# A change to a kernel

A Trainium2 kernel in raw Bass. Each change is traced through the code before it is run; then its result is given, and at the end why.

## The inputs

From the reference program:

~~~python
kernel_name = 'mk_sandwich_d1_jaxref_r2_2f6a4d'
~~~

The reference program's inputs, by name, type and shape:

~~~text
L0_attn_x: float32 [8, 1024, 512]
L0_attn_A: float32 [128, 128]
L0_attn_B_w: float32 [128, 512]
L0_attn_B_b: float32 [128]
L0_attn_C_w: float32 [512, 128]
L0_attn_C_b: float32 [512]
L0_attn_D_w: float32 [512, 512]
L0_attn_D_b: float32 [512]
L0_attn_s_w1: float32 [256, 512]
L0_attn_s_b1: float32 [256]
L0_attn_s_w2: float32 [128, 256]
L0_attn_s_b2: float32 [128]
L0_attn_g_w: float32 [512, 512]
L0_attn_g_b: float32 [512]
L0_ffn_Ws1: float32 [512, 256]
L0_ffn_Ws2: float32 [256, 512]
L0_ffn_W1: float32 [8, 512, 256]
L0_ffn_W2: float32 [8, 256, 512]
L0_ffn_Wr: float32 [512, 8]
~~~

## The kernel

This version passes the check below. Parts that the changes do not touch are left out, as marked.

~~~python
from contextlib import ExitStack
import concourse.bass as bass
from concourse import mybir
ALU = mybir.AluOpType
ACT = mybir.ActivationFunctionType
AX = mybir.AxisListType
F32 = mybir.dt.float32
F32R = mybir.dt.float32r
I32 = mybir.dt.int32
P = 128
EPS = 1e-5
ROUTE_GAP = 16.5
def build(nc, x, xt, A, AT, BwT, Bb, CwT, Cb, DwT, Db, s1T, s1b, s2T, s2b, gwT, gb, Ws1, Ws2, W1, W2, Wr, eye, out):
    NB, T, D = x.shape
    NS = A.shape[0]
    NE, _, FH = W1.shape
    KD = D // P
    KF = FH // P
    L = T // P
    MS = 4
    NM = L // MS
    assert NS == P and D == 512 and FH == 256 and L == 8 and T == P * L
    x_v = x.rearrange("b (c j) d -> b c j d", j=L)
    out_v = out.rearrange("b (c j) d -> b c j d", j=L)
    x1_dram = nc.dram_tensor("x1_scratch", [NB, T, D], F32).ap()
    stat_dram = nc.dram_tensor("ln1_scratch", [NB, NM, P, 2 * MS], F32).ap()
    x1_v = x1_dram.rearrange("b (c j) d -> b c j d", j=L)
    with ExitStack() as ctx:
        def sb(name, shape, dt=F32):
            return ctx.enter_context(nc.sbuf_tensor(name, shape, dt))
        def sem(name):
            return ctx.enter_context(nc.semaphore(name))
        def pair(name, cols):
            return sb(name + "_hi", [P, cols], F32R), sb(name + "_lo", [P, cols], F32R)
# ... lines 35 to 43 left out
        d_bias = sb("d_bias", [1, D])
        xin = sb("xin", [P, L, D])
        xres = sb("xres", [P, L, D])
        work = sb("work", [P, L, D])
        xT_hi = sb("xT_hi", [P, L, KD, P], F32R)
# ... lines 49 to 54 left out
        h2_lo = sb("h2_lo", [P, KF, MS * P], F32R)
        hf = sb("hf", [P, 2, MS * P])
        sg = sb("sg", [P, MS * P])
        u = sb("u", [P, L, P])
# ... lines 59 to 61 left out
        POW = [1, 2, 3, 4, 5, 6, 7, 8, 16, 32, 64, 128, 256, 512]
# ... lines 63 to 85 left out
        TR = [ctx.enter_context(nc.psum_tensor(f"TR{i}", [P, 512], F32)) for i in range(2)]
        TM = [ctx.enter_context(nc.psum_tensor(f"TM{i}", [P, 512], F32)) for i in range(3)]
        FM = [ctx.enter_context(nc.psum_tensor(f"FM{i}", [P, 512], F32)) for i in range(2)]
        SC = ctx.enter_context(nc.psum_tensor("SC", [P, 512], F32))
        BODY = dict(g_done=L, scan_done=15, y_done=L, t_done=L, w1_done=NM * KF, w2_done=L,
# ... lines 91 to 98 left out
        PREP = dict(ft_done=L, h_done=NM * KF, b_done=NM, s_done=NM,
# ... lines 100 to 102 left out
        S = {n: sem(n) for n in (*BODY, *PREP)}
# ... lines 104 to 117 left out
        EDGE = {n: sem("routed_" + n) for n in (
            "x_in", "o_ok", "o_st", "w_in0", "w_in1", "w_free", "ws_in", "var", "rs", "xn", "tr", "xt", "lg", "d", "e",
            "pr", "h", "hr", "hr1", "y", "acc")}
        def body_at(name, b, i=0):
            k = BODY[name]
            return b * k + (k if k == 16 else i + 1)
        def prep_at(name, n, i=0):
            k = PREP[name]
            return n * k + (k if k == 16 else i + 1)
        xres_f = xres[:, :, :].rearrange("p a b -> p (a b)")
        work_f = work[:, :, :].rearrange("p a b -> p (a b)")
        PA = u[:, L - 2, :]
        PP = [u[:, L - 1, :], carry[:, 1:P + 1]]
# ... lines 131 to 137 left out
        FIRST = {"s1": hf[:, 1, 0:FH], "b": hf[:, 1, FH:FH + NS], "g": w_first[:, 0:D], "d": w_first[:, D:2 * D]}
        BIAS_ROWS = {"gb": sg[0:1, :], "Cb": u[0:1, 0:MS, :].rearrange("p a b -> p (a b)"), "Db": d_bias[:, :]}
        LESS_FIRST = {n: i + 1 for i, n in enumerate(["s1", "b", "g", "d"])}
        def kt(ap, n):
            return ap.rearrange("p (k n) -> p k n", n=n)
        PARTS = {"s1": s1_w, "b": b_w, "s2": s2_w, "g": g_w, "d": d_w,
                 "c": c_w, "f1": f1_w, "f2": f2_w}
        PARTS = {n: (hi[:, :], lo[:, :]) for n, (hi, lo) in PARTS.items()}
        HI = {n: i + 1 for i, n in enumerate(PARTS)}
        LO_DVE = {n: i + 1 for i, n in enumerate(["s1", "b", "s2", "g", "d"])}
        LO_POOL = {n: i + 1 for i, n in enumerate(["constants", "c", "f1", "f2"])}
        def lo_of(name):
            return (lo_dve, LO_DVE[name]) if name in LO_DVE else (lo_pool, LO_POOL[name])
        def low_part(eng, name):
            eng.wait_ge(hi_ok, HI[name])
            return eng.tensor_tensor(PARTS[name][1], raw[name], PARTS[name][0].bitcast(F32), ALU.subtract)
        at = {k: apt[:, i, :] for i, k in enumerate(POW)}
        idx = {k: i for i, k in enumerate(POW)}
        POWERS = []
# ... lines 157 to 166 left out
        FIRST_BANKS = [*TM, *TR]
        LAST_BANKS = dict(zip(range(MS, L), (TM[0], TM[1], *TR)))
        def z_bank(rep, j):
            return LAST_BANKS[j] if rep == NB else tm_bank(f"z{j}")
        def first_bank(j):
            return FIRST_BANKS[j % len(FIRST_BANKS)]
        TM_RING = (3, ["g0", "g1", "g2", "z4", "z5", "g3", "z6", "z7", "y0", "g4", "y1", "g5", "y2", "g6", "y3", "g7",
                       "y4", "y5", "y6", "y7", "z0", "z1", "z2", "z3"])
        FM_RING = (2, ["w10", "w11", "h00", "h01", "b0", "s0", "w00", "w01", "h10", "h11", "b1", "s1"])
        TR_RING = (2, ["t0", "t1", "t2", "t3", "t4", "t5", "t6", "t7"])
        HF_RING = (2, ["w10", "w11", "h00", "h01", "w00", "w01", "h10", "h11"])
        for size, order in (TM_RING, FM_RING, TR_RING, HF_RING):
            assert len(order) % size == 0
        TAIL = {"w10", "w11", "z4", "z5", "z6", "z7"}
        PREPS = {"h", "b", "s"}
        def shift(name):
            return -1 if name in TAIL else 1 if name[0] in PREPS else 0
        def slot(ring, name):
            size, order = ring
            return order.index(name) % size
        def before(ring, name, rep):
            size, order = ring
            i, back = order.index(name), 0
            while True:
                i -= size
                if i < 0:
                    i, back = i + len(order), back - 1
                    if rep + back < -1:
                        return None, 0
                if 0 <= rep + back + shift(order[i]) < NB:
                    return order[i], back
        def tm_bank(name):
            return TM[slot(TM_RING, name)]
        def fm_bank(name):
            return FM[slot(FM_RING, name)]
        def tr_bank(name):
            return TR[slot(TR_RING, name)]
        def hf_row(name):
            return hf[:, slot(HF_RING, name), :]
        def wait_free(eng, ring, name, b, rep, freed):
            prev, back = before(ring, name, rep)
            if prev is None:
                return
            batch_of = b + (back + shift(prev))
            item = int(prev[1]) if len(prev) == 2 else KF * int(prev[1]) + int(prev[2])
            sem_name = freed[prev[0]]
            at = prep_at if sem_name in PREP else body_at
            eng.wait_ge(S[sem_name], at(sem_name, batch_of, item))
        TM_FREED = {"g": "gate_ok", "y": "v_ok", "z": "zn_ok"}
        FM_FREED = {"w": "sq_ok", "h": "h1_ok", "b": "u_ok", "s": "s_ok"}
        TR_FREED = {"t": "t_lo"}
        HF_FREED = {"w": "h2lo_ok", "h": "h1lo_ok"}
        NT = NB * L
# ... lines 220 to 224 left out
        q_lg, q_mx, q_pr = q_small[:, 8:16], q_small[:, 16:24], q_small[:, 24:24 + NE]
        q_wr = xres[:, 0, 0:KD * NE].rearrange("p (k n) -> p k n", n=NE)
        def rows(t, i):
            return t[:, i:i + 2, :].rearrange("p a b -> p (a b)")
        q_w1 = [rows(xin, 0).rearrange("p (k n) -> p k n", n=FH), rows(xin, 4).rearrange("p (k n) -> p k n", n=FH)]
        q_w2 = [rows(xin, 2).rearrange("p (k n) -> p k n", n=D), rows(xin, 6).rearrange("p (k n) -> p k n", n=D)]
        q_s1 = rows(xres, 2).rearrange("p (k n) -> p k n", n=FH)
        q_s2 = rows(xres, 4).rearrange("p (k n) -> p k n", n=D)
        x1_t = x1_dram.rearrange("b t d -> (b t) d")
        out_t = out.rearrange("b t d -> (b t) d")
        def take(eng, name, n=1):
            eng.wait_ge(EDGE[name], n)
            eng.sem_inc(EDGE[name], -n)
        def h2_free(eng, i, rep, m):
            if m:
                eng.wait_ge(S["w2_done"], body_at("w2_done", i, m * MS - 1))
            elif rep > 0:
                eng.wait_ge(S["w2_done"], body_at("w2_done", i - 1, L - 1))
        def if_routed(eng):
            eng.wait_ge(flag_ok, 1)
            return eng.If(eng.value_load(flag_i[0:1, 0:1], min_val=0, max_val=1) > 0)
        block = ctx.enter_context(nc.Block())
        @block.sync
        def _(eng):
            def load(name, src, n):
                eng.dma_start(raw[name] if name in ("c", "r") else kt(raw[name], n), src).then_inc(w_ld[name], 16)
            def tiles(w):
                return w.rearrange("(k p) n -> p k n", p=P)
            def load_x(b, m):
                js = slice(m * MS, (m + 1) * MS)
                eng.dma_start(xin[:, js, :], x_v[b][:, js, :]).then_inc(S[f"xin_ld{m}"], 16)
            load_x(0, 0)
            eng.dma_start(PA, A).then_inc(w_ld["a"], 16)
            eng.dma_start(at[1], AT).then_inc(w_ld["a"], 16)
            eng.dma_start(ident[:, :], eye).then_inc(w_ld["a"], 16)
            def load_first(name, src):
                eng.dma_start(FIRST[name], src[0, :].partition_broadcast(P)).then_inc(w_ld[name], 16)
# ... lines 262 to 281 left out
            def store_out(b, h):
                js = slice(2 * h, 2 * h + 2)
                eng.wait_ge(S["out_ok"], body_at("out_ok", b, 2 * h + 1))
                eng.dma_start(out_v[b][:, js, :], work[:, js, :]).then_inc(S[f"out_st{h}"], 16)
            def load_next_x(n, m):
                eng.wait_ge(S["ft_lo"], prep_at("ft_lo", n - 1, m * MS + MS - 1))
                load_x(n, m)
            def norm_rows(b, m):
                js = slice(m * MS, (m + 1) * MS)
                eng.wait_ge(S["l1_rs"], prep_at("l1_rs", b + 1, m))
                eng.dma_start(stat_dram[b + 1][m], mv1[:, js, :].rearrange("p j s -> p (j s)")).then_inc(S[f"st_wr{m}"], 16)
                eng.dma_start(xin[:, js, :], xt[b + 1][:, js, :, :].rearrange("p j k c -> p j (k c)"))\
                   .then_inc(S[f"xt_ld{m}"], 16)
                eng.wait_ge(S[f"st_wr{m}"], body_at(f"st_wr{m}", b))
                if m:
                    eng.wait_ge(S["rows_ok"], body_at("rows_ok", b, m - 1))
                eng.dma_start(rows_in[:, :, :].rearrange("p c s -> p (c s)"),
                              stat_dram[b + 1][m].rearrange("c s -> (c s)").partition_broadcast(P))\
                   .then_inc(S[f"rows_ld{m}"], 16)
            def one_pass(b, rep):
# ... lines 302 to 304 left out
                for m in range(NM):
                    js = slice(m * MS, (m + 1) * MS)
                    if rep > 0:
# ... lines 308 to 311 left out
                        eng.wait_ge(S["out_ok"], body_at("out_ok", b - 1, m * MS + MS - 1))
                    eng.dma_start(xres[:, js, :], x_v[b][:, js, :]).then_inc(S[f"xres_ld{m}"], 16)
                    if rep + 1 < NB:
                        norm_rows(b, m)
                for m in range(NM):
# ... lines 317 to 319 left out
                    eng.wait_ge(S["x1_ok"], body_at("x1_ok", b, m * MS + MS - 1))
                    eng.dma_start(x1_v[b][:, js, :], xres[:, js, :]).then_inc(S[f"x1_st{m}"], 16)
                store_out(b, 0)
                store_out(b, 1)
# ... lines 324 to 359 left out
        def _(eng):
            def mm3(ps, lhs, rhs, first, last):
                eng.matmul(ps, lhs[0], rhs[0], start=first, stop=False)
                eng.matmul(ps, lhs[0], rhs[1], start=False, stop=False)
                return eng.matmul(ps, lhs[1], rhs[0], start=False, stop=last)
            def power(i):
                if i == 0:
                    eng.wait_ge(w_ld["a"], 3 * 16)
                else:
                    eng.wait_ge(pw_cp, i)
                _, lhsT, rhs = POWERS[i]
                eng.matmul(SC[:, 0:P], lhsT, rhs, start=True, stop=True).then_inc(pw_mm, 1)
            def weights(name):
                eng.wait_ge(hi_ok, HI[name])
                eng.wait_ge(*lo_of(name))
# ... lines 375 to 393 left out
            def G(b, rep, j, steps={}):
                if rep == 0 and j == 0:
                    weights("g")
                wait_free(eng, TM_RING, f"g{j}", b, rep, TM_FREED)
                ps = tm_bank(f"g{j}")[:, :]
                for k in range(KD):
                    m = mm3(ps, (xT_hi[:, j, k, :], xT_lo[:, j, k, :]),
                            [w[:, k * D:(k + 1) * D] for w in g_w], k == 0, k == KD - 1)
                    if k == KD - 1:
                        m.then_inc(S["g_done"], 1)
                    if k in steps:
                        scan_step(b, rep, steps[k])
            def Y(b, rep, j):
                if rep == 0 and j == 0:
                    weights("d")
                    weights("c")
                wait_free(eng, TM_RING, f"y{j}", b, rep, TM_FREED)
                ps = tm_bank(f"y{j}")[:, :]
                for k in range(KD):
                    mm3(ps, (xT_hi[:, j, k, :], xT_lo[:, j, k, :]),
                        [w[:, k * D:(k + 1) * D] for w in d_w], k == 0, False)
                eng.wait_ge(S["hs_lo_ok"], body_at("hs_lo_ok", b, j))
                mm3(ps, (hs_hi[:, j % 2, :], hs_lo[:, j % 2, :]), [w[:, :] for w in c_w], False, True)\
                    .then_inc(S["y_done"], 1)
            def transposes(bank, src):
                for k in range(KD):
                    m = eng.transpose(bank[:, k * P:(k + 1) * P], src[:, k * P:(k + 1) * P], ident[:, :])
                return m
            def T(b, rep, j):
                wait_free(eng, TR_RING, f"t{j}", b, rep, TR_FREED)
                eng.wait_ge(S["xn2_ok"], body_at("xn2_ok", b, j))
                transposes(tr_bank(f"t{j}"), work[:, j, :]).then_inc(S["t_done"], 1)
            def FT(b, rep, j):
                if j >= len(FIRST_BANKS):
                    eng.wait_ge(S["ft_lo"], prep_at("ft_lo", 0, j - len(FIRST_BANKS)))
                eng.wait_ge(S["xn_ok"], prep_at("xn_ok", 0, j))
                transposes(first_bank(j), xin[:, j, :]).then_inc(S["ft_done"], 1)
            def W1f(b, rep, m, f, steps={}):
                name = f"w{m}{f}"
# ... lines 433 to 446 left out
            def router_gap():
                eng.wait_ge(gap_ok, 1)
                eng.wait_ge(S["scan_ok"], body_at("scan_ok", NB - 1, BODY["scan_ok"] - 1))
                for k in range(KD):
                    m = eng.matmul(SC[:, P:P + NE * NE], ones,
                                   wr_gap[:, k, :, :].rearrange("p a b -> p (a b)"), start=(k == 0), stop=(k == KD - 1))
                m.then_inc(gap_sum, 1)
# ... lines 454 to 482 left out
            def B(b, rep, m):
                js = slice(m * MS, (m + 1) * MS)
                if rep < 0 and m == 0:
                    weights("b")
                wait_free(eng, FM_RING, f"b{m}", b, rep, FM_FREED)
                for k in range(KD):
                    r = mm3(fm_bank(f"b{m}")[:, :], [w[:, k * NS:(k + 1) * NS] for w in b_w],
                            (xT_hi[:, js, k, :], xT_lo[:, js, k, :]), k == 0, k == KD - 1)
                r.then_inc(S["b_done"], 1)
# ... lines 492 to 669 left out
            def routed_ffn(w1, w2):
                for f in range(KF):
                    for k in range(KD):
                        r = eng.matmul(TM[0][:, f * P:(f + 1) * P], w1[:, k, f * P:(f + 1) * P], q_xT[:, k, :],
                                       start=(k == 0), stop=(k == KD - 1))
                r.then_inc(EDGE["h"], 1)
                take(eng, "hr")
                for f in range(KF):
                    r = eng.matmul(TM[1][:, :], q_h[1][:, f, :], w2[:, f, :], start=(f == 0), stop=(f == KF - 1))
                r.then_inc(EDGE["y"], 1)
                take(eng, "acc")
# ... lines 681 to 697 left out
        def _(eng):
            def high_part(name):
                if name in LESS_FIRST:
                    eng.wait_ge(less_first, LESS_FIRST[name])
                else:
                    eng.wait_ge(w_ld[name], 16)
                eng.activation(PARTS[name][0], raw[name], ACT.Copy).then_inc(hi_ok, 1)
            def copy_power(i):
                eng.wait_ge(pw_mm, i + 1)
                eng.activation(POWERS[i][0], SC[:, 0:P], ACT.Copy).then_inc(pw_cp, 1)
            def gate(b, rep, j):
                eng.wait_ge(S["g_done"], body_at("g_done", b, j))
                if j % 2 == 0 and rep > 0:
                    eng.wait_ge(S[f"out_st{j // 2}"], body_at(f"out_st{j // 2}", b - 1))
                elif rep == 0 and j in (0, 2, 3, 4):
                    eng.wait_ge(*lo_of({0: "s1", 2: "b", 3: "c", 4: "f1"}[j]))
                    if j == 4:
                        eng.wait_ge(*lo_of("f2"))
                eng.activation(work[:, j, :], tm_bank(f"g{j}")[:, :], ACT.Sigmoid).then_inc(S["gate_ok"], 1)
            def hs(b, rep, j):
                if j < L - 1:
                    eng.wait_ge(S["scan_ok"], body_at("scan_ok", b, 8 + j))
                if j >= 2:
                    eng.wait_ge(S["y_done"], body_at("y_done", b, j - 2))
                src = u[:, j, :] if j < L - 1 else carry[:, 1:P + 1]
                eng.activation(hs_hi[:, j % 2, :], src, ACT.Copy).then_inc(S["hs_hi_ok"], 1)
            def t_hi(b, rep, j):
                eng.wait_ge(S["t_done"], body_at("t_done", b, j))
                if j == 0 and rep > 0:
                    eng.wait_ge(S["w1_done"], body_at("w1_done", b - 1, KF * NM - 1))
                elif j % MS == 0 and j:
                    eng.wait_ge(S["w1_done"], body_at("w1_done", b, KF * (j // MS) - 1))
                eng.activation(x2T_hi[:, j % MS, :, :], tr_bank(f"t{j}")[:, :].rearrange("p (k n) -> p k n", n=P),
                               ACT.Copy).then_inc(S["t_hi"], 1)
            def x1_norm(b, rep, j):
                eng.wait_ge(S["x1_nm"], body_at("x1_nm", b, j))
                eng.activation(work[:, j, :], xres[:, j, :], ACT.Identity, bias=nmx[:, j:j + 1], scale=rsx[:, j:j + 1])\
                   .then_inc(S["xn2_ok"], 1)
            def rows_apart(b, rep, m):
                eng.wait_ge(S[f"rows_ld{m}"], body_at(f"rows_ld{m}", b))
                eng.activation(norm_row[:, m, :, :], rows_in[:, :, :].rearrange("p c s -> p s c"), ACT.Copy)\
                   .then_inc(S["rows_ok"], 1)
            def ones_in(b, rep, m):
                eng.wait_ge(S["scaled"], body_at("scaled", b, 2 * m + 1))
                row = xin[0:1, m * MS:(m + 1) * MS, 0:P]
                eng.activation(row, row, ACT.Identity, bias=one[0:1, :], scale=0.0).then_inc(S["ones_ok"], 1)
            def ft_hi(b, rep, j):
                if rep < 0:
                    eng.wait_ge(S["ft_done"], prep_at("ft_done", 0, j))
                    src = first_bank(j)[:, :]
                else:
                    if j % MS == 0:
                        eng.wait_ge(S["ones_ok"], body_at("ones_ok", b, j // MS))
                    eng.wait_ge(S["y_done"], body_at("y_done", b, j))
                    src = xin[:, j, :]
                eng.activation(xT_hi[:, j, :, :], src.rearrange("p (k n) -> p k n", n=P), ACT.Copy)\
                   .then_inc(S["ft_hi"], 1)
            def hidden(b, rep, m, f):
                name = f"w{m}{f}"
                i = b + shift(name)
                eng.wait_ge(S["w1_done"], body_at("w1_done", i, KF * m + f))
                wait_free(eng, HF_RING, name, b, rep, HF_FREED)
                eng.activation(hf_row(name), fm_bank(name)[:, :], ACT.Relu).then_inc(S["relu_ok"], 1)
                eng.wait_ge(S["relu_ok"], body_at("relu_ok", i, KF * m + f))
                h2_free(eng, i, rep, m)
                eng.activation(h2_hi[:, f, :], hf_row(name), ACT.Square).then_inc(S["h2hi_ok"], 1)
            def sig(b, rep, m, f):
                name = f"h{m}{f}"
                eng.wait_ge(S["h_done"], prep_at("h_done", b + 1, KF * m + f))
                if rep < 0 and (m, f) == (0, 0):
                    eng.wait_ge(w_ld["small"], 3 * 16)
                elif rep < 0 and (m, f) == (0, 1):
                    eng.wait_ge(less_first, LESS_FIRST["b"])
                wait_free(eng, HF_RING, name, b, rep, HF_FREED)
                eng.activation(hf_row(name), fm_bank(name)[:, :], ACT.Sigmoid, bias=b_col[:, f:f + 1])\
                   .then_inc(S["sig_ok"], 1)
            def s_gate(b, rep, m):
                eng.wait_ge(S["s_done"], prep_at("s_done", b + 1, m))
                if rep < 0 and m == 0:
                    eng.wait_ge(less_first, LESS_FIRST["g"])
                if m or rep >= 0:
                    eng.wait_ge(S["u_ok"], prep_at("u_ok", b + 1 if m else b, (m - 1) % NM))
                eng.activation(sg[:, :], fm_bank(f"s{m}")[:, :], ACT.Sigmoid, bias=b_col[:, 2:3])\
                   .then_inc(S["s_ok"], 1)
            def zn(b, rep, j):
                eng.wait_ge(S["z_nm"], body_at("z_nm", b + shift(f"z{j}"), j))
                eng.activation(work[:, j, :], z_bank(rep, j)[:, :], ACT.Identity, bias=nmz[:, j:j + 1],
                               scale=rsz[:, j:j + 1]).then_inc(S["zn_ok"], 1)
            def first_tail(b, rep):
                a = (b, rep)
                gate(*a, 0)
                hs(*a, 0)
                gate(*a, 1)
                gate(*a, 2)
                gate(*a, 3)
                hs(*a, 1)
# ... lines 794 to 965 left out
            def routed_ffn():
                take(eng, "h")
                h = TM[0][:, 0:FH].rearrange("p (f n) -> p f n", n=P)
                eng.activation(q_h[0], h, ACT.Relu).then_inc(EDGE["hr1"], 1)
                take(eng, "hr1")
                eng.activation(q_h[1], q_h[0], ACT.Square).then_inc(EDGE["hr"], 1)
# ... lines 972 to 981 left out
        def _(eng):
            def link(ins):
                ins.then_inc(chain, 1)
                eng.wait_ge(chain, 1)
                eng.sem_inc(chain, -1)
            def stats(src, i, mv):
                link(eng.bn_stats(st6[:, i, :], src))
                link(eng.bn_aggr(mv, st6[:, i, :]))
            def ln1_stats(n, j):
                if j % MS == 0:
                    eng.wait_ge(S[f"xin_ld{j // MS}"], prep_at(f"xin_ld{j // MS}", n))
                stats(xin[:, j, :], 0, mv1[:, j, :])
                if j % MS == MS - 1:
                    m = j // MS
                    js = slice(m * MS, (m + 1) * MS)
                    eng.tensor_scalar(ve1[:, js], mv1[:, js, 1], EPS, None, ALU.add).then_inc(S["l1_var"], 1)
            def ln1_norm(n, j):
                eng.wait_ge(S["l1_rs"], prep_at("l1_rs", n, j // MS))
                if j % MS == 0:
                    eng.memset(xin[:, j:j + MS, 0:1], 1.0)
                eng.tensor_scalar(xin[:, j, 1:D], xin[:, j, 1:D], mv1[:, j, 0:1], mv1[:, j, 1:2],
                                  ALU.subtract, ALU.mult).then_inc(S["xn_ok"], 1)
            def by_rows(i, row, op):
                m, s = divmod(2 * i, MS)
                xT = xin[:, 2 * i:2 * i + 2, :].rearrange("p j (k c) -> p j k c", c=P)
                r = norm_row[:, m, :, :].rearrange("p (j s) c -> p j s c", s=2)[:, s:s + 2, row, :]
                return eng.tensor_tensor(xT, xT, r.unsqueeze(2).to_broadcast([P, 2, KD, P]), op)
            def less_mean(b, rep, i):
                if i % 2 == 0:
                    m = i // 2
                    eng.wait_ge(S[f"xt_ld{m}"], body_at(f"xt_ld{m}", b))
                    eng.wait_ge(S["rows_ok"], body_at("rows_ok", b, m))
                by_rows(i, 0, ALU.subtract).then_inc(S["less_mean"], 1)
            def scaled(b, rep, i):
                eng.wait_ge(S["less_mean"], body_at("less_mean", b, i))
                by_rows(i, 1, ALU.mult).then_inc(S["scaled"], 1)
            def less_first_of(name):
                eng.wait_ge(w_ld[name], 2 * 16)
                first = FIRST[name]
                n = first.shape[1]
                w = kt(raw[name], n)
                k = w.shape[1]
                r = eng.tensor_tensor(w, w, first.unsqueeze(1).to_broadcast([P, k, n]), ALU.subtract)
                if name in ("g", "d"):
                    link(r)
                    r = eng.tensor_copy(w[0:1, 0, :], BIAS_ROWS["gb"] if name == "g" else BIAS_ROWS["Db"])
                r.then_inc(less_first, 1)
            def add_biases():
                eng.wait_ge(w_ld["bias"], 3 * 16)
                link(eng.tensor_tensor(BIAS_ROWS["Db"], BIAS_ROWS["Cb"], BIAS_ROWS["Db"], ALU.add))
            def low(name):
                low_part(eng, name).then_inc(lo_dve, 1)
# ... lines 1034 to 1046 left out
            def hs_low(b, rep, j):
                eng.wait_ge(S["hs_hi_ok"], body_at("hs_hi_ok", b, j))
                src = u[:, j, :] if j < L - 1 else carry[:, 1:P + 1]
                eng.tensor_tensor(hs_lo[:, j % 2, :], src, hs_hi[:, j % 2, :].bitcast(F32), ALU.subtract)\
                   .then_inc(S["hs_lo_ok"], 1)
            def attn(b, rep, j):
                eng.wait_ge(S["y_done"], body_at("y_done", b, j))
                eng.wait_ge(S["gate_ok"], body_at("gate_ok", b, j))
                eng.tensor_tensor(work[:, j, :], tm_bank(f"y{j}")[:, :], work[:, j, :], ALU.mult)\
                   .then_inc(S["v_ok"], 1)
                eng.wait_ge(S["v_ok"], body_at("v_ok", b, j))
                stats(work[:, j, :], 1, mvv[:, j, :])
                eng.tensor_scalar(rsv[:, j:j + 1], mvv[:, j, 1:2], EPS, None, ALU.add).then_inc(S["v_var"], 1)
            def attn_norm(b, rep, j):
                eng.wait_ge(S["v_rs"], body_at("v_rs", b, j))
                eng.tensor_scalar(work[:, j, :], work[:, j, :], mvv[:, j, 0:1], rsv[:, j:j + 1],
                                  ALU.subtract, ALU.mult).then_inc(S["vn_ok"], 1)
            def x1_stats(b, rep, j):
                eng.wait_ge(S["x1_ok"], body_at("x1_ok", b, j))
                stats(xres[:, j, :], 2, mvx[:, j, :])
                eng.tensor_scalar(rsx[:, j:j + 1], mvx[:, j, 1:2], EPS, None, ALU.add).then_inc(S["x1_var"], 1)
            def low_of(dst, src, hi):
                return eng.tensor_tensor(dst, src.rearrange("p (k n) -> p k n", n=P), hi.bitcast(F32), ALU.subtract)
            def t_low(b, rep, j):
                eng.wait_ge(S["t_hi"], body_at("t_hi", b, j))
                low_of(x2T_lo[:, j % MS, :, :], tr_bank(f"t{j}")[:, :], x2T_hi[:, j % MS, :, :]).then_inc(S["t_lo"], 1)
            def ft_low(b, rep, j):
                eng.wait_ge(S["ft_hi"], prep_at("ft_hi", b + 1, j))
                src = first_bank(j)[:, :] if rep < 0 else xin[:, j, :]
                low_of(xT_lo[:, j, :, :], src, xT_hi[:, j, :, :]).then_inc(S["ft_lo"], 1)
            def h1(b, rep, m, f):
                name, i = f"h{m}{f}", KF * m + f
                h = hf_row(name)
                eng.wait_ge(S["sig_ok"], prep_at("sig_ok", b + 1, i))
                eng.scalar_tensor_tensor(out=h, in0=fm_bank(name)[:, :], scalar=b_col[:, f:f + 1], in1=h,
                                         op0=ALU.add, op1=ALU.mult).then_inc(S["h1_ok"], 1)
                eng.wait_ge(S["h1_ok"], prep_at("h1_ok", b + 1, i))
                if m or rep >= 0:
                    eng.wait_ge(S["s_done"], prep_at("s_done", b + 1 if m else b, (m - 1) % NM))
                eng.tensor_copy(h1_hi[:, f, :], h).then_inc(S["h1hi_ok"], 1)
            def u_of(b, rep, m):
                eng.wait_ge(S["s_ok"], prep_at("s_ok", b + 1, m))
                eng.wait_ge(S["b_done"], prep_at("b_done", b + 1, m))
                if rep < 0 and m:
                    eng.wait_ge(pw_mm, 20)
                if rep >= 0:
                    eng.wait_ge(S["hs_hi_ok"], body_at("hs_hi_ok", b, min(m * MS + MS - 1, L - 2)))
                js = slice(m * MS, (m + 1) * MS)
                eng.scalar_tensor_tensor(out=u[:, js, :].rearrange("p a b -> p (a b)"), in0=fm_bank(f"b{m}")[:, :],
                                         scalar=b_col[:, 3:4], in1=sg[:, :], op0=ALU.add, op1=ALU.mult)\
                   .then_inc(S["u_ok"], 1)
# ... lines 1098 to 1113 left out
            def router_gap():
                eng.wait_ge(w_ld["r"], 16)
                eng.memset(ones, 1.0)
                link(eng.tensor_tensor(wr_gap, wr[:, :, :].unsqueeze(3).to_broadcast([P, KD, NE, NE]),
                                       wr[:, :, :].unsqueeze(2).to_broadcast([P, KD, NE, NE]), ALU.subtract))
                eng.tensor_tensor(wr_gap, wr_gap, wr_gap, ALU.mult)\
                   .then_inc(gap_ok, 1)
            def route_flag():
                eng.wait_ge(gap_sum, 1)
                link(eng.tensor_reduce(gap_max[:, :], SC[:, P:P + NE * NE], AX.X, ALU.max))
                eng.tensor_scalar(flag_i[:, :], gap_max[:, :], ROUTE_GAP * ROUTE_GAP / D, None, ALU.is_ge)\
                   .then_inc(flag_ok, 1)
            def last_outs(i):
                j = L - 2 + i
                eng.wait_ge(S["zn_ok"], body_at("zn_ok", NB - 1, j))
                eng.tensor_tensor(work[:, j, :], work[:, j, :], xres[:, j, :], ALU.add).then_inc(last_out, 1)
            def z_stats(b, rep, j):
                i = b + shift(f"z{j}")
                eng.wait_ge(S["w2_done"], body_at("w2_done", i, j))
                stats(z_bank(rep, j)[:, :], 3, mvz[:, j, :])
                eng.tensor_scalar(rsz[:, j:j + 1], mvz[:, j, 1:2], EPS, None, ALU.add).then_inc(S["z_var"], 1)
            def first_tail(b, rep):
                a = (b, rep)
                scan_add(*a, 0)
                ln1_stats(b + 1, 0)
                scan_add(*a, 1)
                ln1_stats(b + 1, 1)
                scan_add(*a, 2)
                scan_add(*a, 3)
                scan_add(*a, 4)
                scan_add(*a, 5)
                scan_add(*a, 6)
                scan_add(*a, 7)
                ln1_stats(b + 1, 2)
                scan_add(*a, 8)
                ln1_stats(b + 1, 3)
                scan_add(*a, 9)
                scan_add(*a, 10)
                scan_add(*a, 11)
                hs_low(*a, 0)
                ln1_stats(b + 1, 4)
                scan_add(*a, 12)
                scan_add(*a, 13)
                ln1_stats(b + 1, 5)
                hs_low(*a, 1)
                scan_add(*a, 14)
                ln1_stats(b + 1, 6)
                ln1_stats(b + 1, 7)
            def tail(b, rep):
                a = (b, rep)
                scan_add(*a, 0)
                ln1_stats(b + 1, 0)
                scan_add(*a, 1)
                ln1_stats(b + 1, 1)
                scan_add(*a, 2)
                scan_add(*a, 3)
                scan_add(*a, 4)
                h2(*a, 1, 0)
                scan_add(*a, 5)
                scan_add(*a, 6)
                scan_add(*a, 7)
                scan_add(*a, 8)
                ln1_stats(b + 1, 2)
                scan_add(*a, 9)
                h2(*a, 1, 1)
                scan_add(*a, 10)
                hs_low(*a, 0)
                scan_add(*a, 11)
                ln1_stats(b + 1, 3)
                ln1_stats(b + 1, 4)
                scan_add(*a, 12)
                z_stats(*a, 4)
                z_stats(*a, 5)
                scan_add(*a, 13)
                hs_low(*a, 1)
                ln1_stats(b + 1, 5)
                z_stats(*a, 6)
                z_stats(*a, 7)
                ln1_stats(b + 1, 6)
                ln1_stats(b + 1, 7)
                scan_add(*a, 14)
            def body(b, rep):
                a = (b, rep)
                attn(*a, 0)
                less_mean(*a, 0)
                less_mean(*a, 1)
                scaled(*a, 0)
                scaled(*a, 1)
                attn_norm(*a, 0)
                hs_low(*a, 2)
                attn(*a, 1)
                hs_low(*a, 3)
                ft_low(*a, 0)
                attn_norm(*a, 1)
                x1_stats(*a, 0)
                hs_low(*a, 4)
                x1_stats(*a, 1)
                attn(*a, 2)
                ft_low(*a, 1)
                less_mean(*a, 2)
                attn_norm(*a, 2)
                attn(*a, 3)
                scaled(*a, 2)
                ft_low(*a, 2)
                ft_low(*a, 3)
                attn_norm(*a, 3)
                t_low(*a, 0)
                x1_stats(*a, 2)
                t_low(*a, 1)
                attn(*a, 4)
                less_mean(*a, 3)
                hs_low(*a, 5)
                attn_norm(*a, 4)
                h1(*a, 0, 0)
                x1_stats(*a, 3)
                attn(*a, 5)
                h1(*a, 0, 1)
                x1_stats(*a, 4)
                t_low(*a, 2)
                attn_norm(*a, 5)
                scaled(*a, 3)
                hs_low(*a, 6)
                u_of(*a, 0)
                t_low(*a, 3)
                x1_stats(*a, 5)
                ft_low(*a, 4)
                attn(*a, 6)
                h2(*a, 0, 0)
                ft_low(*a, 5)
                attn_norm(*a, 6)
                hs_low(*a, 7)
                h2(*a, 0, 1)
                ft_low(*a, 6)
                attn(*a, 7)
                ft_low(*a, 7)
                z_stats(*a, 0)
                x1_stats(*a, 6)
                z_stats(*a, 1)
                attn_norm(*a, 7)
                h1(*a, 1, 0)
                x1_stats(*a, 7)
                z_stats(*a, 2)
                t_low(*a, 4)
                t_low(*a, 5)
                h1(*a, 1, 1)
                t_low(*a, 6)
                u_of(*a, 1)
                z_stats(*a, 3)
                t_low(*a, 7)
            def last_tail(b, rep):
                a = (b, rep)
                scan_add(*a, 0)
                scan_add(*a, 1)
                scan_add(*a, 2)
                scan_add(*a, 3)
                scan_add(*a, 4)
                scan_add(*a, 5)
                scan_add(*a, 6)
                scan_add(*a, 7)
                h2(*a, 1, 0)
                scan_add(*a, 8)
                h2(*a, 1, 1)
                scan_add(*a, 9)
                scan_add(*a, 10)
                scan_add(*a, 11)
                scan_add(*a, 12)
                z_stats(*a, 4)
                hs_low(*a, 0)
                z_stats(*a, 5)
                scan_add(*a, 13)
                z_stats(*a, 6)
                scan_add(*a, 14)
                hs_low(*a, 1)
                z_stats(*a, 7)
                router_gap()
            def last_body(b, rep):
                a = (b, rep)
                attn(*a, 0)
                attn(*a, 1)
                attn_norm(*a, 0)
                hs_low(*a, 2)
                x1_stats(*a, 0)
                attn_norm(*a, 1)
                hs_low(*a, 3)
                attn(*a, 2)
                hs_low(*a, 4)
                x1_stats(*a, 1)
                attn_norm(*a, 2)
                attn(*a, 3)
                attn_norm(*a, 3)
                x1_stats(*a, 2)
                x1_stats(*a, 3)
                t_low(*a, 0)
                hs_low(*a, 5)
                attn(*a, 4)
                hs_low(*a, 6)
                t_low(*a, 1)
                attn_norm(*a, 4)
                attn(*a, 5)
                t_low(*a, 2)
                t_low(*a, 3)
                hs_low(*a, 7)
                attn_norm(*a, 5)
                x1_stats(*a, 4)
                attn(*a, 6)
                x1_stats(*a, 5)
                h2(*a, 0, 0)
                attn_norm(*a, 6)
                attn(*a, 7)
                x1_stats(*a, 6)
                attn_norm(*a, 7)
                t_low(*a, 4)
                h2(*a, 0, 1)
                x1_stats(*a, 7)
                t_low(*a, 5)
                z_stats(*a, 0)
                z_stats(*a, 1)
                t_low(*a, 6)
                t_low(*a, 7)
                z_stats(*a, 2)
                z_stats(*a, 3)
            eng.memset(carry[:, 0:1], 0.0)
            ln1_stats(0, 0)
            ln1_stats(0, 1)
            ln1_stats(0, 2)
            ln1_stats(0, 3)
            less_first_of("s1")
            ln1_norm(0, 0)
            ln1_norm(0, 1)
            ln1_norm(0, 2)
            ln1_norm(0, 3)
            ln1_stats(0, 4)
            ln1_stats(0, 5)
            ft_low(-1, -1, 0)
            ft_low(-1, -1, 1)
            low("s1")
            ft_low(-1, -1, 2)
            ln1_stats(0, 6)
            ft_low(-1, -1, 3)
            ln1_stats(0, 7)
            add_biases()
            less_first_of("b")
            ln1_norm(0, 4)
            ln1_norm(0, 5)
            less_first_of("g")
            low("b")
            h1(-1, -1, 0, 0)
            ln1_norm(0, 6)
            h1(-1, -1, 0, 1)
            low("s2")
            ft_low(-1, -1, 4)
            ft_low(-1, -1, 5)
            ln1_norm(0, 7)
            ft_low(-1, -1, 6)
            u_of(-1, -1, 0)
            ft_low(-1, -1, 7)
            less_first_of("d")
            low("g")
            h1(-1, -1, 1, 0)
            h1(-1, -1, 1, 1)
            low("d")
            u_of(-1, -1, 1)
            first_tail(0, 0)
            body(0, 0)
            for b in range(1, NB - 1):
                tail(b, 1)
                body(b, 1)
            last_tail(NB - 1, NB - 1)
            last_body(NB - 1, NB - 1)
            h2(NB, NB, 1, 0)
            h2(NB, NB, 1, 1)
            z_stats(NB, NB, 4)
            z_stats(NB, NB, 5)
            z_stats(NB, NB, 6)
            z_stats(NB, NB, 7)
            route_flag()
            last_outs(0)
            last_outs(1)
            def routed_norm(dst, src):
                link(eng.bn_stats(st6[:, 0, :], src))
                link(eng.bn_aggr(q_mv, st6[:, 0, :]))
                eng.tensor_scalar(q_rs, q_mv[:, 1:2], EPS, None, ALU.add).then_inc(EDGE["var"], 1)
                take(eng, "rs")
                return eng.tensor_scalar(dst, src, q_mv[:, 0:1], q_rs, ALU.subtract, ALU.mult)
            with if_routed(eng):
                with eng.Fori(0, NT) as t:
                    take(eng, "x_in", 16)
                    routed_norm(q_xn, q_x1).then_inc(EDGE["xn"], 1)
                    take(eng, "lg")
                    link(eng.tensor_copy(q_lg, SC[:, 0:NE]))
                    link(eng.max(q_mx, q_lg))
                    eng.tensor_tensor(q_d, q_mx[:, 1:2], q_mx[:, 0:1], ALU.subtract).then_inc(EDGE["d"], 1)
                    take(eng, "e")
                    link(eng.tensor_scalar(q_d, q_d, 1.0, None, ALU.add))
                    link(eng.reciprocal(q_d, q_d))
                    link(eng.tensor_scalar(q_d, q_d, 1.0, None, ALU.is_ge))
                    link(eng.tensor_scalar(q_pr, q_lg, q_mx[:, 0:1], q_d, ALU.is_equal, ALU.mult))
                    eng.memset(flag[:, 2:3], 0.0).then_inc(EDGE["pr"], 1)
                    take(eng, "y")
                    link(eng.tensor_copy(q_acc, TM[1][:, :]))
                    eng.sem_inc(EDGE["acc"], 1)
                    with eng.Fori(0, NE) as e:
                        take(eng, "y")
                        link(eng.scalar_tensor_tensor(out=q_acc, in0=TM[1][:, :], scalar=q_pr[:, bass.ds(e, 1)],
                                                      in1=q_acc, op0=ALU.mult, op1=ALU.add))
                        eng.sem_inc(EDGE["acc"], 1)
                    link(routed_norm(q_xn, q_acc))
                    eng.tensor_tensor(q_o, q_xn, q_x1, ALU.add).then_inc(EDGE["o_ok"], 1)
        @block.gpsimd
        def _(eng):
            eng.memset(negh[:, :], -0.5)
            eng.memset(one[:, :], 1.0).then_inc(lo_pool, 1)
            eng.wait_ge(lo_pool, LO_POOL["constants"])
            def power(dst, src, n):
                return eng.tensor_tensor(dst, src, negh[:, 0:n], ALU.pow)
            def link(ins):
                ins.then_inc(pool_chain, 1)
                eng.wait_ge(pool_chain, 1)
                eng.sem_inc(pool_chain, -1)
            def minus_shift(dst, mean, rs):
                return eng.tensor_scalar(dst, mean, rs, -1.0, ALU.mult, ALU.mult)
            def ln1_rs(n, m):
                eng.wait_ge(S["l1_var"], prep_at("l1_var", n, m))
                js = slice(m * MS, (m + 1) * MS)
                power(mv1[:, js, 1], ve1[:, js], MS).then_inc(S["l1_rs"], 1)
            def v_rs(b, j):
                eng.wait_ge(S["v_var"], body_at("v_var", b, j))
                power(rsv[:, j:j + 1], rsv[:, j:j + 1], 1).then_inc(S["v_rs"], 1)
            def x1_rs(b, j):
                eng.wait_ge(S["x1_var"], body_at("x1_var", b, j))
                link(power(rsx[:, j:j + 1], rsx[:, j:j + 1], 1))
                minus_shift(nmx[:, j:j + 1], mvx[:, j, 0:1], rsx[:, j:j + 1]).then_inc(S["x1_nm"], 1)
            def z_rs(b, j):
                eng.wait_ge(S["z_var"], body_at("z_var", b, j))
                link(power(rsz[:, j:j + 1], rsz[:, j:j + 1], 1))
                minus_shift(nmz[:, j:j + 1], mvz[:, j, 0:1], rsz[:, j:j + 1]).then_inc(S["z_nm"], 1)
            def x1(b, j):
                if j % MS == 0:
                    m = j // MS
                    eng.wait_ge(S[f"xres_ld{m}"], body_at(f"xres_ld{m}", b))
                eng.wait_ge(S["vn_ok"], body_at("vn_ok", b, j))
                eng.tensor_tensor(xres[:, j, :], work[:, j, :], xres[:, j, :], ALU.add).then_inc(S["x1_ok"], 1)
            def outs(b, j):
                eng.wait_ge(S["zn_ok"], body_at("zn_ok", b, j))
                eng.tensor_tensor(work[:, j, :], work[:, j, :], xres[:, j, :], ALU.add).then_inc(S["out_ok"], 1)
            def low(name):
                low_part(eng, name).then_inc(lo_pool, 1)
            def h1_low(n, m, f):
                name, i = f"h{m}{f}", KF * m + f
                eng.wait_ge(S["h1hi_ok"], prep_at("h1hi_ok", n, i))
                eng.tensor_tensor(h1_lo[:, f, :], hf_row(name), h1_hi[:, f, :].bitcast(F32),
                                  ALU.subtract).then_inc(S["h1lo_ok"], 1)
            def first_tail(b):
                ln1_rs(b + 1, 0)
                ln1_rs(b + 1, 1)
            def tail(b):
                ln1_rs(b + 1, 0)
                z_rs(b - 1, 4)
                z_rs(b - 1, 5)
                outs(b - 1, 4)
                outs(b - 1, 5)
                z_rs(b - 1, 6)
                z_rs(b - 1, 7)
                outs(b - 1, 6)
                outs(b - 1, 7)
                ln1_rs(b + 1, 1)
            def body(b):
                v_rs(b, 0)
                x1(b, 0)
                v_rs(b, 1)
                x1(b, 1)
                x1_rs(b, 0)
                x1_rs(b, 1)
                v_rs(b, 2)
                x1(b, 2)
                v_rs(b, 3)
                x1_rs(b, 2)
                x1(b, 3)
                v_rs(b, 4)
                h1_low(b + 1, 0, 0)
                x1(b, 4)
                x1_rs(b, 3)
                h1_low(b + 1, 0, 1)
                v_rs(b, 5)
                x1(b, 5)
                x1_rs(b, 4)
                v_rs(b, 6)
                x1(b, 6)
                x1_rs(b, 5)
                v_rs(b, 7)
                x1_rs(b, 6)
                z_rs(b, 0)
                x1(b, 7)
                h1_low(b + 1, 1, 0)
                z_rs(b, 1)
                x1_rs(b, 7)
                z_rs(b, 2)
                h1_low(b + 1, 1, 1)
                outs(b, 0)
                outs(b, 1)
                outs(b, 2)
                z_rs(b, 3)
                outs(b, 3)
            def last_tail(b):
                z_rs(b - 1, 4)
                z_rs(b - 1, 5)
                outs(b - 1, 4)
                outs(b - 1, 5)
                z_rs(b - 1, 6)
                outs(b - 1, 6)
                z_rs(b - 1, 7)
                outs(b - 1, 7)
            def last_body(b):
                v_rs(b, 0)
                v_rs(b, 1)
                x1(b, 0)
                x1_rs(b, 0)
                x1(b, 1)
                x1_rs(b, 1)
                v_rs(b, 2)
                x1(b, 2)
                v_rs(b, 3)
                x1(b, 3)
                x1_rs(b, 2)
# ... lines 1538 to 1584 left out
def kernel(**inputs):
# ... lines 1586 to 1593 left out
    def give(name, array):
        array = np.ascontiguousarray(array)
        arrays[name] = array
        args.append(nc.dram_tensor(name, array.shape, mybir.dt.from_np(array.dtype), kind="ExternalInput").ap())
# ... lines 1598 to 1605 left out
    out = nc.dram_tensor("out_0", a["x"].shape, F32, kind="ExternalOutput").ap()
# ... lines 1607 to 1610 left out
~~~

## The check

Each version is built for the chip and then run in the instruction-level simulator with its race detector on. The run must end, and the outputs must be finite and agree with the reference within bounds. A version can fail by a data race, a semaphore race, a deadlock, NaN or inf, wrong values, a read of memory that it has not written, or a refusal by the build. The simulator fills memory that was never written with NaN and refuses most reads of bytes that still belong to an earlier tile. The race detector takes semaphore waits and drains, with what follows from them, as order. Queue order serves between TensorE's matmuls and transposes, except in the row-tile case below; on another engine it does not order a compute instruction's write after an earlier compute instruction's read, whatever the distance. It also counts as data races, when nothing orders them, two engines on one PSUM bank and 32-partition quadrant, reads included; two matmuls from different row tiles of one tiling mode into one bank and quadrant; and two Pool instructions in which different Q7 cores both read or both write the same 16 partitions, the cores being counted from each operand's start partition. A wait on an engine's compute instruction covers its earlier compute instructions. Most reads of SBUF or PSUM bytes last written under another tensor's name are refused, padding included.

## Change 1, to the kernel above

~~~diff
--- before.py
+++ after.py
@@ -1333,6 +1333,7 @@
                 z_stats(*a, 2)
                 z_stats(*a, 3)
             eng.memset(carry[:, 0:1], 0.0)
+            link(eng.transpose(xres[:, 0, :], xin[:, 0, :]))
             ln1_stats(0, 0)
             ln1_stats(0, 1)
             ln1_stats(0, 2)
~~~

### Trace

1. The diff has one hunk. In the VectorE block, between `eng.memset(carry[:, 0:1], 0.0)` and `ln1_stats(0, 0)`, it adds `link(eng.transpose(xres[:, 0, :], xin[:, 0, :]))`. It reads `xin[:, 0, :]` ([128, 512] F32, SBUF), writes `xres[:, 0, :]` (same shape) and uses semaphore `chain`. No PSUM bank is touched.

2. Who writes `xin[:, 0, :]` before this read? The sync queue issues `load_x(0, 0)` first: `eng.dma_start(xin[:, js, :], x_v[b][:, js, :]).then_inc(S[f"xin_ld{m}"], 16)` with js = 0:4. That DMA covers row 0 of `xin`. It is the only printed writer of those bytes before the start of the VectorE work.

3. Which wait on VectorE covers that DMA? The first is in `ln1_stats(0, 0)`: j = 0, so `eng.wait_ge(S["xin_ld0"], prep_at("xin_ld0", 0))`. The semaphore `xin_ld0` counts 16 per load, so prep_at gives 0*16 + 16 = 16. This wait stands after the added line. Before the added line the VectorE stream has only the memset of `carry[:, 0:1]`, which waits for nothing. Could something earlier in the block wait? Between `def _(eng):` and the memset there are only function definitions, apart from lines 1034 to 1046 and 1098 to 1113, which sit among the definitions; 1034 to 1046 lie between `low` and `hs_low`, 1098 to 1113 between `u_of` and `router_gap`, where `scan_add` and `h2` must be defined. Nothing printed there is executed at block entry.

4. Does `link` supply the missing order? It does `ins.then_inc(chain, 1)`, `eng.wait_ge(chain, 1)`, `eng.sem_inc(chain, -1)`. This orders the transpose before the following VectorE instructions, not after the load. The chain value goes 0, 1, 0, so the next `link` in `stats` starts from 0 again. No semaphore fault comes from it.

5. So the read of `xin[:, 0, :]` is unordered against the DMA write. The Trainium skill's DMA page states that the data has landed only once the full increment of 16 has arrived. At kernel start the DMA has about 2 µs of fixed cost, while VectorE reaches the transpose after one tiny memset. The read therefore meets the bytes while the load is outstanding, and no semaphore separates the two.

6. Is the transpose legal? The operands are [128, 512] F32 in SBUF on both sides, equal shapes, both dimensions multiples of 32. The VectorE transpose works in 32×32 blocks, going SBUF to SBUF. Whether the builder takes 4-byte elements in this form is not stated by the Trainium skill; it describes a 32×32 flop array and gives bf16 timing. No printed line shows a refusal, so the operand check stays with a residual doubt rather than a finding.

7. What about the write to `xres[:, 0, :]`? In one_pass for rep 0, `eng.dma_start(xres[:, js, :], x_v[b][:, js, :])` writes the same bytes later. Lines 302 to 304 and 308 to 311 are not shown, and the printed rep > 0 waits do not apply at rep 0. Is some order present anyway? `norm_rows(b, 0)` stands after the load and so does not cover it. Whether `xres` also stages weights (`raw` entries are in left-out lines) cannot be told. This write-after-write may be a second race, but the lines that would decide it are absent.

8. Would the values matter? `xres[:, 0, :]` is overwritten by the load before `x1(b, 0)` reads it behind `xres_ld0`, so in the usual timing the transpose result is dead. Values would then agree with the reference, and neither NaN nor wrong numbers in an output is the leading failure.

9. Might the simulator report an unwritten read instead? `xin` is NaN-filled until the load lands, and the transpose would run about that early. If the memory check fires at execution, a read of never-written memory, or NaN on the way, is the alternative form of the same fault. The race detector sees a DMA write and a VectorE read of the same bytes with no wait between them, whichever of the two happens first in time.

10. Weighing: the missing wait before the new read is certain on every schedule. The possible clash on `xres` is secondary, and legality is a smaller doubt. The forecast is a data race on `xin[:, 0, :]` between `load_x(0, 0)` and the added transpose, with an unwritten read as the nearest rival.

Verdict before the run: it fails with a data race (chance of passing: 3 in 100).

### Result

The version read memory that it had not written, or went out of bounds.

~~~text
RuntimeError: Attempt to read data for sbuf tensor xin (id: 24) accessed memory that's uninitialized
~~~

## Trying a fix

Steps 3, 5 and 9 already hold the fault: the uninitialized `xin` in the message is row 0, read before the `xin_ld0` wait for 16. The repair needs that wait ahead of the transpose. Step 7's write to `xres` likely also meets staged weights, so the sync queue must hold its later loads until the transpose is done.

~~~diff
--- before.py
+++ after.py
@@ -255,4 +255,5 @@
                 eng.dma_start(xin[:, js, :], x_v[b][:, js, :]).then_inc(S[f"xin_ld{m}"], 16)
             load_x(0, 0)
+            eng.wait_ge(S["l1_var"], prep_at("l1_var", 0, 0))
             eng.dma_start(PA, A).then_inc(w_ld["a"], 16)
             eng.dma_start(at[1], AT).then_inc(w_ld["a"], 16)
@@ -1334,4 +1335,5 @@
                 z_stats(*a, 3)
             eng.memset(carry[:, 0:1], 0.0)
+            eng.wait_ge(S["xin_ld0"], prep_at("xin_ld0", 0))
             link(eng.transpose(xres[:, 0, :], xin[:, 0, :]))
             ln1_stats(0, 0)
~~~

The first wait makes row 0 complete before the read. The second puts every later sync DMA, including loads into `xres`, after the transpose, since `l1_var` follows it behind `chain`. No cycle arises: the four `ln1_stats` calls before that increment need only `xin_ld0`, issued earlier. No semaphore total changes. What remains is a load into `xres` issued by another queue in left-out lines, or a simulator limit on the 4-byte transpose. Chance of passing: 83 in 100.

The patched version passed the check.

The run confirms the patched version in the simulator; it was not run on a chip. The `xin_ld0` wait cures the early read and keeps the change whole. The `l1_var` wait adds more order than the transpose needs: it holds PA, AT, `ident` and all later sync DMAs behind four rows of statistics. It rests on left-out lines: they decide whether weights are staged in `xres`, and whether the printed rep 0 load into `xres` is already ordered after the transpose. No run tested either hunk alone. In the text of the try, "the first wait" is the one on `xin_ld0`, which the diff prints second, and "the second" is the one on `l1_var`.

## Why change 1 failed

The check's rule decides the case: most reads of memory that was never written are refused, this VectorE transpose's read included. The Trainium skill's DMA page adds that data has landed only at the full count of 16. Before the change, the first VectorE read of these bytes was `stats(xin[:, j, :], 0, mv1[:, j, :])`, which stands behind the wait in `ln1_stats(0, 0)`.

On a chip the early read would take stale or partly landed bytes. Harm to the output is unclear: no printed line uses the transposed result, but what the left-out lines keep or load in `xres` early is not shown.

The trace in hindsight. Steps 2, 3 and 5 found the missing wait. The slip is in steps 9 and 10: "whichever of the two happens first in time" was taken to make a race the first report, and "unwritten read" was left as "the nearest rival". Step 9 raised the memory check only as an "if". The code showed a memset and then the read, with no wait for the load; the message shows that the bytes were still unwritten, so the memory check came first.

Step 8 is too firm: it calls the result dead and the values equal, although step 7 had left open whether `xres` stages weights. Step 6's doubt about a 4-byte transpose is answered for the simulator, since the patched version runs that form into `xres`. Step 7's possible clash on `xres` stays open: the patched version orders the later sync DMAs behind the transpose, and no run had the `xin_ld0` wait without the `l1_var` wait.

To carry over. When a read is inserted at the head of an engine's stream, find the first wait on the load that fills its source and check that it stands above the read. If the read is one of those that the memory check refuses and it runs ahead of the load, with nothing having written those bytes yet, forecast an uninitialized read ahead of a data race.
